# A change to a kernel

A Trainium2 kernel in Tile for eight cores. Each change is traced through the code before it is run; then its result is given, and at the end why.

## The inputs

From the reference program:

~~~python
kernel_name = 'mk_adaln_d1_jaxref_r4_297c4b'
~~~

The reference program's inputs, by name, type and shape, before any split over the cores:

~~~text
L0_attn_hidden_states: bfloat16 [2, 2048, 256]
L0_attn_ln_gamma: bfloat16 [256]
L0_attn_ln_beta: bfloat16 [256]
L0_attn_W_qkv: bfloat16 [768, 256]
L0_attn_b_qkv: bfloat16 [768]
L0_attn_W_out: bfloat16 [256, 256]
L0_attn_b_out: bfloat16 [256]
L0_ffn_gate_w: bfloat16 [8, 256]
L0_ffn_gate_b: bfloat16 [8]
L0_ffn_w1: bfloat16 [8, 256, 256]
L0_ffn_b1: bfloat16 [8, 256]
L0_ffn_w2: bfloat16 [8, 256, 256]
L0_ffn_b2: bfloat16 [8, 256]
L0_ffn_w3: bfloat16 [8, 256, 256]
L0_ffn_b3: bfloat16 [8, 256]
L0_c: bfloat16 [2, 256]
L0_wmod: bfloat16 [256, 1536]
~~~

## The kernel

This version passes the check below.

~~~python
import numpy as np
import concourse.bass as bass
import concourse.tile as tile
from concourse import mybir
from concourse.libnrt import (
    PhysicalAddress,
    get_dma_mask_from_physical,
    logical_to_physical_core_id,
)
from concourse.masks import make_identity
F32 = mybir.dt.float32
BF = mybir.dt.bfloat16
U32 = mybir.dt.uint32
ALU = mybir.AluOpType
ACTF = mybir.ActivationFunctionType
ET = mybir.EngineType
EPS = 1e-5
VW = 17
SLOT = 1024 + 4 * 16 * VW
BLOCKS = [(0, 0, 128), (1, 0, 128), (2, 0, 128), (3, 0, 64), (3, 64, 64)]
TORD = (0, 2, 1, 3)
RATE = 0.58
def input_shard_spec():
    return {
        "L0_attn_hidden_states": ("core_a", ("core_b", "hbm"), None),
        "L0_c": ("core_a", None),
    }
def _phys(arm, r):
    chip = arm.logical - arm.logical % 8
    return logical_to_physical_core_id(chip + r, arm.node_id_4, trn_type="TRN2")
def _engines(mask, n, taken=0):
    mine = [e for e in range(16) if (mask & ~taken) >> e & 1][:n]
    assert len(mine) == n
    return sum(1 << e for e in mine)
def kernel(tc, ins, outs):
    nc = tc.nc
    V, S, P, T = nc.vector, nc.scalar, nc.gpsimd, nc.tensor
    g = lambda n: ins["L0_" + n]
    x_d, c_d, wmod_d = g("attn_hidden_states"), g("c"), g("wmod")
    out_d = outs[0]
    nb = len(BLOCKS)
    with (
        tc.sbuf_pool(name="sb", bufs=1) as sb,
        tc.sbuf_pool(name="wk", bufs=2) as wk,
        tc.psum_pool(name="ps", bufs=1) as ps,
    ):
        rot = [6, 7]
        def bank(k, shape, dt=F32, name="bk"):
            return ps.tile(shape, dt, offset=2048 * k, name=name)
        def otile(shape, dt=F32):
            rot.append(rot.pop(0))
            return bank(rot[-1], shape, dt, "o")
        res = sb.tile([128, 4, 256], BF, name="res")
        gbuf = sb.tile([128, 4, 8, 256], BF, name="gbuf")
        rslow = sb.tile([128, 4, 256], BF, name="rslow")
        gslow = sb.tile([128, 4, 8, 256], BF, name="gslow")
        rall = sb.tile([128, 4, 17], F32, name="rall")
        flag = sb.tile([128, 2], BF, name="flag")
        gflag = sb.tile([128, 8, 2], BF, name="gflag")
        ok = sb.tile([1, 1], mybir.dt.int32, name="ok")
        cc = sb.tile([128, 2], BF, name="cc")
        nc.scalar.dma_start(out=cc[:], in_=c_d[0].rearrange("(c p) -> p c", p=128))
        xt = sb.tile([128, 4, 256], BF, name="xt")
        xv = x_d[0].rearrange("(t p) f -> p t f", p=128)
        nc.sync.dma_start(out=xt[:, 0:2], in_=xv[:, 0:2])
        wm = sb.tile([128, 2, 512], BF, name="wm")
        wm2 = sb.tile([128, 2, 1024], BF, name="wm2")
        wmv = wmod_d[:, :].rearrange("(c p) n -> p c n", p=128)
        nc.sync.dma_start(out=wm[:], in_=wmv[:, :, 0:512])
        nc.sync.dma_start(out=xt[:, 2:4], in_=xv[:, 2:4])
        wqkv = sb.tile([128, 6, 256], BF, name="wqkv")
        nc.sync.dma_start(out=wqkv[:], in_=g("attn_W_qkv")[:, :].rearrange("(n p) f -> p n f", p=128))
        pcol = sb.tile([128, 10], BF, name="pcol")
        nc.sync.dma_start(out=pcol[:, 0:2], in_=g("attn_ln_gamma")[:].rearrange("(c p) -> p c", p=128))
        nc.sync.dma_start(out=pcol[:, 2:4], in_=g("attn_ln_beta")[:].rearrange("(c p) -> p c", p=128))
        nc.sync.dma_start(out=pcol[:, 4:10], in_=g("attn_b_qkv")[:].rearrange("(c p) -> p c", p=128))
        tab = np.zeros((128, 14), np.float32)
        par = (np.arange(128) // 16) % 2
        tab[:, 0] = 0.25 * (par == 0)
        tab[:, 1] = 0.25 * (par == 1)
        tab[:, 2:10] = np.arange(8)
        for r in range(4):
            tab[32 * r : 32 * r + 32, 10 + r] = 1.0
        tab_d = nc.inline_tensor(tab)
        ct = sb.tile([128, 14], F32, name="ct")
        nc.sync.dma_start(ct[:], tab_d[:])
        nc.sync.dma_start(out=wm2[:], in_=wmv[:, :, 512:1536])
        wo = sb.tile([128, 2, 256], BF, name="wo")
        nc.sync.dma_start(out=wo[:], in_=g("attn_W_out")[:, :].rearrange("(n p) f -> p n f", p=128))
        rows = sb.tile([24, 256], BF, name="rows")
        nc.sync.dma_start(out=rows[0:8, :], in_=g("ffn_gate_w")[:, :])
        nc.sync.dma_start(out=rows[8:16, :], in_=g("ffn_b1")[:, :])
        nc.sync.dma_start(out=rows[16:24, :], in_=g("ffn_b2")[:, :])
        bo = sb.tile([128, 256], BF, name="bo")
        nc.sync.dma_start(out=bo[:], in_=g("attn_b_out")[:].partition_broadcast(128))
        gateb = sb.tile([128, 8], BF, name="gateb")
        nc.sync.dma_start(out=gateb[:], in_=g("ffn_gate_b")[:].partition_broadcast(128))
        brow = sb.tile([128, 2, 2, 128], BF, name="brow")
        nc.gpsimd.memset(brow[:], 0.0)
        for l, nm in enumerate(("ffn_b1", "ffn_b2")):
            for o in range(2):
                nc.sync.dma_start(out=brow[4 * o : 4 * o + 4, l],
                                  in_=g(nm)[:, o * 128 : o * 128 + 128].rearrange("(p j) f -> j p f", p=2))
        b3 = sb.tile([8, 256], BF, name="b3")
        nc.sync.dma_start(out=b3[:], in_=g("ffn_b3")[:, :])
        w1 = sb.tile([128, 8, 2, 256], BF, name="w1")
        w2 = sb.tile([128, 8, 2, 256], BF, name="w2")
        w3 = sb.tile([128, 8, 2, 256], BF, name="w3")
        order = tc.manual_schedule(engines={ET.PE, ET.Activation, ET.DVE, ET.Pool})
        order.__enter__()
        warm = sb.tile([128, 1], F32, name="warm")
        V.memset(warm[:], 0.0)
        S.activation(warm[:], warm[:], ACTF.Exp)
        negsel = sb.tile([128, 16], F32, name="negsel")
        nhalf = sb.tile([128, 4], F32, name="nhalf")
        V.memset(nhalf[:], -0.5)
        idb = sb.tile([128, 128], BF, name="idb")
        make_identity(nc, idb[:])
        kv0 = sb.tile([128, SLOT], BF, name="kv0")
        kvr = [sb.tile([128, SLOT], BF, name=f"kvr{d}") for d in range(3)]
        def vslot(t):
            return t[:, 1024:SLOT].rearrange("p (t h e) -> p t h e", t=4, h=16)
        P.memset(vslot(kv0)[:, :, :, 16:17], 1.0)
        idf = sb.tile([128, 128], F32, name="idf")
        make_identity(nc, idf[:])
        def rstd(dst, var, sl=slice(0, 128)):
            n = dst.shape[1]
            P.tensor_scalar(dst, var, EPS, None, op0=ALU.add)
            P.tensor_tensor(dst, dst, nhalf[sl, 0:n], op=ALU.pow)
        mv = sb.tile([128, 4, 2], F32, name="mv")
        rs = sb.tile([128, 4], F32, name="rs")
        def ln_stats(dst_mv, src):
            st = wk.tile([128, 6], F32, name="st", bufs=4)
            V.bn_stats(out=st[:], in_=src)
            V.bn_aggr(out=dst_mv, in_=st[:])
        for t in range(2):
            ln_stats(mv[:, t, :], xt[:, t, :])
        rstd(rs[:, 0:2], mv[:, 0:2, 1])
        nm1 = sb.tile([128, 1], F32, name="nm1")
        P.tensor_scalar(nm1[:], mv[:, 1, 0:1], rs[:, 1:2], -1.0, op0=ALU.mult, op1=ALU.mult)
        ex = sb.tile([128, 2], F32, name="ex")
        S.activation(ex[:], cc[:], ACTF.Exp, scale=-1.0)
        V.tensor_scalar(ex[:], ex[:], 1.0, None, op0=ALU.add)
        V.reciprocal(ex[:], ex[:])
        sbc = sb.tile([128, 2, 2, 128], BF, name="sbc")
        V.tensor_tensor(sbc[:, 0], ex[:].unsqueeze(2).to_broadcast([128, 2, 128]),
                        cc[:].unsqueeze(2).to_broadcast([128, 2, 128]), op=ALU.mult)
        shi = sbc[:, 0, :, 0]
        for t in range(2, 4):
            ln_stats(mv[:, t, :], xt[:, t, :])
        rstd(rs[:, 2:4], mv[:, 2:4, 1])
        colsa = sb.tile([128, 10], F32, name="colsa")
        V.tensor_copy(colsa[:], pcol[:])
        sa = sb.tile([128, 256], F32, name="sa")
        c1 = sb.tile([128, 256], F32, name="c1")
        pms = [bank(6, [128, 256], name="pm"), bank(7, [128, 256], name="pm")]
        for half in (1, 0):
            for k in range(2):
                T.matmul(pms[half][:], lhsT=sbc[:, 0, k, :], rhs=wm[:, k, half * 256 : half * 256 + 256], start=k == 0, stop=k == 1)
        n1 = sb.tile([128, 256], F32, name="n1")
        S.activation(n1[:], xt[:, 1, :], ACTF.Identity, bias=nm1[:], scale=rs[:, 1:2])
        V.tensor_scalar(c1[:], pms[1][:], 1.0, None, op0=ALU.add)
        S.copy(sa[:], pms[0][:])
        wT = sb.tile([128, 2, 768], BF, name="wT")
        wTr = sb.tile([128, 2, 512], BF, name="wTr")
        pw = [bank(c, [128, 768], BF, "pw") for c in range(2)]
        for c in range(2):
            for n in range(6):
                T.transpose(pw[c][:, n * 128 : n * 128 + 128], wqkv[:, n, c * 128 : c * 128 + 128], idb[:])
        for c in range(2):
            S.activation(wT[:, c, :], pw[c][:], ACTF.Copy, scale=colsa[:, c : c + 1])
        for c in range(2):
            S.copy(wTr[:, c, 0:256], pw[c][:, 0:256])
        h = sb.tile([128, 4, 256], F32, name="h")
        ys = sb.tile([128, 4, 256], BF, name="ys")
        xnT = sb.tile([128, 2, 4, 128], BF, name="xnT")
        qp = sb.tile([128, 2, 4, 2, 128], BF, name="qp")
        qz = [sb.tile([128, 4, 2, 2, 128], BF, name=f"qz{t}") for t in range(4)]
        bqc = sb.tile([128, 2], F32, name="bqc")
        mv2s, rs2s, nm2s = {}, {}, {}
        def stats(t):
            tmp = wk.tile([128, 256], F32, name="tmp")
            V.scalar_tensor_tensor(tmp[:], xt[:, t, :], mv[:, t, 0:1], c1[:], op0=ALU.subtract, op1=ALU.mult)
            V.scalar_tensor_tensor(h[:, t, :], tmp[:], rs[:, t : t + 1], sa[:], op0=ALU.mult, op1=ALU.add)
        def stats2(t):
            mv2s[t] = mv2 = wk.tile([128, 2], F32, name="mv2", bufs=4)
            rs2s[t] = rs2 = wk.tile([128, 1], F32, name="rs2", bufs=4)
            nm2s[t] = nm2 = wk.tile([128, 1], F32, name="nm2", bufs=4)
            ln_stats(mv2[:], h[:, t, :])
            V.tensor_scalar(rs2[:], mv2[:, 1:2], EPS, None, op0=ALU.add)
            P.tensor_tensor(rs2[:], rs2[:], nhalf[:, 0:1], op=ALU.pow)
            if t < 3:
                P.tensor_scalar(nm2[:], mv2[:, 0:1], rs2[:], -1.0, op0=ALU.mult, op1=ALU.mult)
        def norm2(t):
            if t < 3:
                S.activation(ys[:, t, :], h[:, t, :], ACTF.Identity, bias=nm2s[t][:], scale=rs2s[t][:])
            else:
                V.tensor_scalar(ys[:, t, :], h[:, t, :], mv2s[t][:, 0:1], rs2s[t][:], op0=ALU.subtract, op1=ALU.mult)
        turned = {}
        def turn(t):
            turned[t] = pt = bank(2 if t == 0 else 7, [128, 256], BF, "pt")
            for c in range(2):
                T.transpose(pt[:, c * 128 : c * 128 + 128], ys[:, t, c * 128 : c * 128 + 128], idb[:])
        def x_evac(t):
            V.tensor_copy(xnT[:, :, t, :], turned[t][:].rearrange("p (c q) -> p c q", c=2))
        def q_mm(t, pq):
            for n in range(2):
                for c in range(2):
                    T.matmul(pq[:, n * 128 : n * 128 + 128], lhsT=wT[:, c, n * 128 : n * 128 + 128],
                             rhs=xnT[:, c, t, :], start=c == 0, stop=c == 1)
        def q_evac(t, pq):
            for n in range(2):
                V.scalar_tensor_tensor(
                    qp[:, n, t], pq[:, n * 128 : n * 128 + 128].unsqueeze(1).to_broadcast([128, 2, 128]),
                    bqc[:, n : n + 1], ct[:, 0:2].unsqueeze(2).to_broadcast([128, 2, 128]),
                    op0=ALU.add, op1=ALU.mult)
        pkvs = {}
        def proj(t):
            if t == 0:
                pkvs["q"] = pq = bank(4, [128, 256], name="pq")
                q_mm(0, pq[:])
            if t == 0:
                pk, pv = bank(3, [128, 256], name="pk")[:], bank(5, [128, 256], name="pv")[:]
            else:
                pkv = bank((0, 5, 6, 6)[t], [128, 512], name="pkv")
                pk, pv = pkv[:, 0:256], pkv[:, 256:512]
            pkvs[t] = pk, pv
            for n in range(2):
                for c in range(2):
                    T.matmul(pk[:, n * 128 : n * 128 + 128], lhsT=wT[:, c, 256 + n * 128 : 384 + n * 128],
                             rhs=xnT[:, c, t, :], start=c == 0, stop=c == 1)
            for c in range(2):
                T.matmul(pv, lhsT=xnT[:, c, t, :], rhs=wT[:, c, 512:768], start=c == 0, stop=c == 1)
        def k_evac(t):
            (S.copy if t == 0 else V.tensor_copy)(kv0[:, 0:1024].rearrange("p (n q) -> p n q", n=2)[:, :, t * 128 : t * 128 + 128],
                          pkvs[t][0].rearrange("p (n q) -> p n q", n=2))
        def v_evac(t):
            (S.copy if t < 1 else V.tensor_copy)(
                vslot(kv0)[:, t, :, 0:16], pkvs[t][1].rearrange("p (h d) -> p h d", h=16))
        cctx = tc.collective(replica_groups=[list(range(8))], shared_outs=[k[:] for k in kvr] + [gbuf[:], gslow[:], gflag[:]], sems=5 + nb)
        cx = cctx.__enter__()
        def send():
            for arm in tc.SwitchCoreId([ET.Pool]):
                me = arm.logical % 8
                taken = 0
                for d in range(1, 4):
                    ph = _phys(arm, me ^ d)
                    m = _engines(get_dma_mask_from_physical(arm.pa.phys, ph), 5, taken)
                    taken |= m
                    pa = PhysicalAddress.from_phys(ph)
                    cx.remote_dma_fused([bass.RemoteDMATransfer(
                        dma_engine_mask=m, srcs=[kv0[:]],
                        dsts=[bass.Dst(kvr[d - 1][:], rid=pa.rid, pnc=pa.pnc, write_sem=cx.sems[d - 1].sem)])])
            for d in range(3):
                cx.wait_inc(cx.sems[d], 5, acquire=[kvr[d][:]])
        def slot(kt):
            return kv0[:] if kt < 4 else kvr[kt // 4 - 1][:]
        def kslot(n, kt):
            j = TORD[kt % 4]
            return slot(kt)[:, n * 512 + j * 128 : n * 512 + j * 128 + 128]
        cols = sb.tile([128, 2, 24], F32, name="cols")
        ga = sb.tile([128, 256], F32, name="ga")
        gb = sb.tile([128, 256], F32, name="gb")
        gbb = sb.tile([128, 256], BF, name="gbb")
        modc = sb.tile([128, 4], F32, name="modc")
        woT = sb.tile([128, 2, 256], BF, name="woT")
        boe = sb.tile([128, 256], F32, name="boe")
        base = sb.tile([128, 4, 256], F32, name="base")
        wtmp = sb.tile([128, 4, 2, 2, 32], BF, name="wtmp")
        ind = sb.tile([128, 8, 64], BF, name="ind")
        ones = sb.tile([128, 128], BF, name="ones")
        def setup():
            for w, nm in ((w1, "ffn_w1"), (w2, "ffn_w2"), (w3, "ffn_w3")):
                P.tensor_copy(w[0:1, 0, 0, 0:1], kvr[0][0:1, 0:1])
                nc.sync.dma_start(out=w[:], in_=g(nm)[:, :, :].rearrange("e (c p) o -> p e c o", p=128))
            sf = sb.tile([128, 2], F32, name="sf")
            V.tensor_tensor(sf[:], ex[:], cc[:], op=ALU.mult)
            V.tensor_tensor(sbc[:, 1], sf[:].unsqueeze(2).to_broadcast([128, 2, 128]), sbc[:, 0], op=ALU.subtract)
            for t in range(4):
                if t:
                    pq = otile([128, 256])
                    q_mm(t, pq[:])
                    q_evac(t, pq[:])
                    yield 0.8, -9
                for r in range(4):
                    V.tensor_scalar(qz[t][:, r], qp[:, :, t], ct[:, 10 + r : 11 + r], None, op0=ALU.mult)
                spread.add(t)
                yield 0.8, -9
            pm2 = otile([128, 2, 256])
            for i, off in enumerate((0, 768)):
                for k in range(4):
                    T.matmul(pm2[:, i], lhsT=sbc[:, k // 2, k % 2, :], rhs=wm2[:, k % 2, off : off + 256], start=k == 0, stop=k == 3)
            src = wk.tile([128, 2, 256], F32, name="gsrc", bufs=1)
            V.tensor_copy(src[:], pm2[:])
            sg = wk.tile([128, 2, 256], F32, name="sg", bufs=1)
            V.tensor_scalar(sg[:], src[:], 0.0, 2.0, op0=ALU.is_ge, op1=ALU.mult)
            V.tensor_scalar(sg[:], sg[:], -1.0, None, op0=ALU.add)
            V.scalar_tensor_tensor(src[:], src[:], -1.0, src[:], op0=ALU.mult, op1=ALU.max)
            for i, dst in enumerate((ga, gb)):
                V.scalar_tensor_tensor(dst[:], src[:, i], 0.25, sg[:, i], op0=ALU.max, op1=ALU.mult)
            yield 1.2, 0.3
            pv = otile([128, 2, 256], BF)
            for c in range(2):
                for n in range(2):
                    T.transpose(pv[:, c, n * 128 : n * 128 + 128], wqkv[:, 4 + n, c * 128 : c * 128 + 128], idb[:])
            V.tensor_copy(wTr[:, :, 256:512], pv[:])
            yield 1.2, 0.3
            woN = sb.tile([128, 2, 256], BF, name="woN")
            pw = otile([128, 2, 256], BF)
            for c in range(2):
                for n in range(2):
                    T.transpose(pw[:, c, n * 128 : n * 128 + 128], wo[:, n, c * 128 : c * 128 + 128], idb[:])
            V.tensor_copy(woN[:], pw[:])
            for i in range(4):
                V.tensor_copy(wtmp[:, i], wo[:, i % 2, :].rearrange("o (t r e) -> o r t e", t=2, r=4)[:, 2 * (i // 2) : 2 * (i // 2) + 2])
            yield 1.2, 0.3
            pbv = otile([128, 2])
            for n in range(2):
                for c in range(2):
                    T.matmul(pbv[:, n : n + 1], lhsT=wTr[:, c, 256 + n * 128 : 384 + n * 128], rhs=pcol[:, 2 + c : 3 + c],
                             start=c == 0, stop=c == 1)
            bvc = sb.tile([128, 2], F32, name="bvc")
            V.tensor_tensor(bvc[:], pbv[:], colsa[:, 8:10], op=ALU.add)
            bvb = sb.tile([128, 2, 128], BF, name="bvb")
            V.tensor_copy(bvb[:], bvc[:].unsqueeze(2).to_broadcast([128, 2, 128]))
            yield 0.6, -9
            pb = otile([128, 256])
            for c in range(2):
                T.matmul(pb[:], lhsT=bvb[:, c, :], rhs=woN[:, c, :], start=c == 0, stop=c == 1)
            V.tensor_tensor(boe[:], pb[:], bo[:], op=ALU.add)
            for t in range(4):
                P.tensor_tensor(base[:, t, :], h[:, t, :], boe[:], op=ALU.add)
                P.tensor_tensor(base[:, t, :], base[:, t, :], ga[:], op=ALU.mult)
                P.tensor_tensor(base[:, t, :], base[:, t, :], xt[:, t, :], op=ALU.add)
            yield 0.6, -9
            pw = otile([128, 2, 256], BF)
            for c in range(2):
                for n in range(2):
                    T.transpose(pw[:, c, n * 128 : n * 128 + 128], wtmp[:, 2 * c + n].rearrange("p a b c -> p (a b c)"), idb[:])
            V.tensor_tensor(woT[:], pw[:], ga[:].unsqueeze(1).to_broadcast([128, 2, 256]), op=ALU.mult)
            yield 0.6, -9
            pt = otile([128, 2, 24], BF)
            for c in range(2):
                T.transpose(pt[:, c, :], rows[:, c * 128 : c * 128 + 128], idb[0:24, 0:24])
            V.tensor_copy(cols[:], pt[:])
            yield 0.6, -9
            pc = otile([128, 4])
            for j in range(4):
                off = 256 + 128 * j
                for k in range(2):
                    T.matmul(pc[:, j : j + 1], lhsT=wm2[:, k, off : off + 128], rhs=shi[:, k : k + 1], start=k == 0, stop=k == 1)
            V.tensor_copy(modc[:, 0:2], pc[:, 0:2])
            V.tensor_scalar(modc[:, 2:4], pc[:, 2:4], 1.0, None, op0=ALU.add)
            V.tensor_copy(gbb[:], gb[:])
            V.tensor_copy(ind[:], idb[:, 0:8].unsqueeze(2).to_broadcast([128, 8, 64]))
            V.memset(ones[:], 1.0)
            V.tensor_tensor(b3[:], b3[:], gbb[0:8], op=ALU.mult)
            yield 0.6, -9
            for e in range(8):
                V.tensor_tensor(w3[:, e], w3[:, e], gbb[:].unsqueeze(1).to_broadcast([128, 2, 256]), op=ALU.mult)
                yield 0.6, -9
        sent = []
        def flush_out(b):
            blk, p0, nq = BLOCKS[b]
            od = out_d[:, :, :].rearrange("a (r b p) f -> b p (a r) f", r=4, p=128)
            nc.sync.dma_start(out=od[blk][p0 : p0 + nq], in_=gbuf[p0 : p0 + nq, blk])
        tail = []
        def finish(b):
            if slow:
                return
            blk, p0, nq = BLOCKS[b]
            sl = slice(p0, p0 + nq)
            sent.append(cx.remote_dma_broadcast_einops(
                gbuf[sl, blk], res[sl, blk, :], remote_sem=cx.sems[3 + b], repeat="R p f -> S p R f"))
            if b:
                flush_out(b - 1)
            cx.wait_inc(cx.sems[3 + b], sent[b], acquire=[gbuf[sl, blk]])
        slow = []
        def guard():
            cl = wk.tile([128, 68], F32, name="cl", bufs=1)
            flat = rall[:].rearrange("p a b -> p (a b)")
            c2 = wk.tile([128, 68], F32, name="c2", bufs=1)
            P.tensor_scalar(cl[:], flat, 1e-33, None, op0=ALU.is_ge)
            P.tensor_scalar(c2[:], flat, 1e30, None, op0=ALU.is_le)
            P.tensor_tensor(c2[:], cl[:], c2[:], op=ALU.mult)
            return c2
        def guard2(c2):
            V.tensor_reduce(flag[:, 0:1], c2[:], axis=mybir.AxisListType.X, op=ALU.min)
            P.tensor_copy(flag[:, 1:2], flag[:, 0:1])
            fsent = cx.remote_dma_broadcast_einops(
                gflag[:], flag[:], remote_sem=cx.sems[3 + nb], repeat="R p f -> S p R f")
            cx.wait_inc(cx.sems[3 + nb], fsent, acquire=[gflag[:]])
        def verdict():
            pf = otile([1, 16])
            T.matmul(pf[:], lhsT=ones[:, 0:1], rhs=gflag[:].rearrange("p a b -> p (a b)"), start=True, stop=True)
            okf = wk.tile([1, 1], F32, name="okf", bufs=1)
            V.tensor_reduce(okf[:], pf[:], axis=mybir.AxisListType.X, op=ALU.min)
            V.tensor_scalar(ok[:], okf[:], 127.5, None, op0=ALU.is_ge)
        def redo():
            slow.append(True)
            V.tensor_scalar(negsel[:], idb[:, 0:16], -1.0, None, op0=ALU.mult)
            V.tensor_tensor(negsel[:], negsel[:], idb[:, 16:32], op=ALU.subtract)
            nonlocal ctx
            for b, (t, p0, nq) in enumerate(BLOCKS):
                ctx = bank(5, [128, 512], name="ctx")
                V.memset(ctx[:], 0.0)
                sl = slice(p0, p0 + nq)
                m = wk.tile([128, 16], F32, name="rowmax")
                part = wk.tile([128, 4], F32, name="part")
                for hd in range(16):
                    n, r, par_ = hd // 8, hd % 8 // 2, hd % 2
                    for s in range(4):
                        sp = bank(s, [128, 512], name="smax")
                        T.matmul(sp[sl], lhsT=qz[t][:, r, n, par_, sl], rhs=slot(4 * s)[:, n * 512 : n * 512 + 512],
                                 start=True, stop=True)
                        V.tensor_reduce(part[sl, s : s + 1], sp[sl], axis=mybir.AxisListType.X, op=ALU.max)
                    V.tensor_reduce(m[sl, hd : hd + 1], part[sl], axis=mybir.AxisListType.X, op=ALU.max)
                mp = wk.tile([128, 128], BF, name="mparts")
                V.memset(mp[:], 0.0)
                V.tensor_copy(mp[sl, 0:16], m[sl])
                V.tensor_tensor(m[sl], m[sl], mp[sl, 0:16], op=ALU.subtract)
                V.tensor_copy(mp[sl, 16:32], m[sl])
                mt = otile([128, 128], BF)
                T.transpose(mt[:], mp[:], idb[:])
                mz = wm2[:].rearrange("p a (b c) -> p (a b) c", c=128)
                for hd in range(16):
                    V.tensor_scalar(mz[:, hd, 0:nq], mt[:, sl], negsel[:, hd : hd + 1], None, op0=ALU.mult)
                for kt in range(16):
                    pts = []
                    for r in range(4):
                        sp = bank(r, [128, 4 * nq], name="sslow")
                        for n in range(2):
                            T.matmul(sp[:, n * 2 * nq : (n + 1) * 2 * nq].rearrange("p (a q) -> p a q", a=2),
                                     lhsT=kslot(n, kt), rhs=qz[t][:, r, n, :, sl], start=True, stop=False)
                            T.matmul(sp[:, n * 2 * nq : (n + 1) * 2 * nq].rearrange("p (a q) -> p a q", a=2),
                                     lhsT=ones[:], rhs=mz[:, 8 * n + 2 * r : 8 * n + 2 * r + 2, 0:nq], start=False, stop=True)
                        pt = wk.tile([128, 1536], BF, name="pt", bufs=6)
                        S.activation(pt[:, 0 : 4 * nq], sp[:], ACTF.Exp)
                        pts.append(pt)
                    for r in range(4):
                        for ii in range(4):
                            hd = 8 * (ii // 2) + 2 * r + ii % 2
                            T.matmul(ctx[32 * ii : 32 * ii + VW, r * nq : r * nq + nq],
                                     lhsT=vslot(slot(kt))[:, TORD[kt % 4], hd, :], rhs=pts[r][:, ii * nq : ii * nq + nq],
                                     start=kt == 0 and r == 0, stop=kt == 15, skip_group_check=True)
                for _ in post(b):
                    pass
                for _ in side.pop():
                    pass
            inc = 0
            for blk in range(4):
                inc += cx.remote_dma_broadcast_einops(
                    gslow[:, blk], rslow[:, blk, :], remote_sem=cx.sems[4 + nb], repeat="R p f -> S p R f")
            cx.wait_inc(cx.sems[4 + nb], inc, acquire=[gslow[:]])
            od = out_d[:, :, :].rearrange("a (r b p) f -> b p (a r) f", r=4, p=128)
            for blk in range(4):
                nc.sync.dma_start(out=od[blk], in_=gslow[:, blk])
        def post(b):
            blk, p0, nq = BLOCKS[b]
            sl = slice(p0, p0 + nq)
            cT = wk.tile([128, 4, 128], BF, name="cT")
            src = ctx[:, 0 : 4 * nq].rearrange("p (r q) -> p r q", r=4)
            V.tensor_copy(cT[:, :, 0:nq], src)
            yield 0.7, 0.3
            tp = otile([128, 16, 32], BF)
            for r in range(4):
                T.transpose(tp[sl, 4 * r : 4 * r + 4, :].rearrange("p a b -> p (a b)"), cT[:, r, 0:nq], idb[:])
            rden = rall[:, blk, 0:16]
            V.reciprocal(rden[sl], tp[sl, :, 16])
            cn = wk.tile([128, 16, 16], BF, name="cn")
            V.tensor_tensor(cn[sl], tp[sl, :, 0:16], rden[sl].unsqueeze(2).to_broadcast([nq, 16, 16]), op=ALU.mult)
            yield 0.6, 0.5
            tp2 = otile([128, 2, 128], BF)
            cnf = cn[sl].rearrange("p a b -> p (a b)")
            for c in range(2):
                T.transpose(tp2[:, c, 0:nq], cnf[:, c * 128 : c * 128 + 128], idb[sl, sl])
            cnT = wk.tile([128, 2, 128], BF, name="cnT")
            V.tensor_copy(cnT[:, :, 0:nq], tp2[:, :, 0:nq])
            yield 0.2, 0.5
            ao = otile([128, 256])
            for c in range(2):
                T.matmul(ao[sl], lhsT=cnT[:, c, 0:nq], rhs=woT[:, c, :], start=c == 0, stop=c == 1)
            x1 = wk.tile([128, 256], F32, name="x1", bufs=4)
            V.tensor_tensor(x1[sl], ao[sl], base[sl, blk, :], op=ALU.add)
            mv = wk.tile([128, 2], F32, name="mvp")
            st = wk.tile([128, 6], F32, name="stp")
            V.bn_stats(out=st[sl], in_=x1[sl])
            V.bn_aggr(out=mv[sl], in_=st[sl])
            rs = rall[:, blk, 16:17]
            V.tensor_scalar(rs[sl], mv[sl, 1:2], EPS, None, op0=ALU.add)
            P.tensor_tensor(rs[sl], rs[sl], nhalf[sl, 0:1], op=ALU.pow)
            yield 1.2, 1.4
            if b == nb - 1 and not slow:
                c2 = guard()
            z = wk.tile([128, 256], F32, name="z")
            V.tensor_scalar(z[sl], x1[sl], mv[sl, 0:1], rs[sl], op0=ALU.subtract, op1=ALU.mult)
            h2f = wk.tile([128, 2, 128], F32, name="h2f")
            h2 = wk.tile([128, 2, 128], BF, name="h2", bufs=4)
            for c in range(2):
                zt = otile([128, 128])
                T.transpose(zt[:, 0:nq], z[sl, c * 128 : c * 128 + 128], idf[sl, sl])
                V.tensor_scalar(h2f[:, c, 0:nq], zt[:, 0:nq], modc[:, 2 + c : 3 + c], modc[:, c : c + 1],
                                op0=ALU.mult, op1=ALU.add)
            V.tensor_copy(h2[:, :, 0:nq], h2f[:, :, 0:nq])
            yield 1.2, 0.9
            cw = wk.tile([128, 8], F32, name="cw", bufs=4)
            cwT = wk.tile([8, 128], BF, name="cwT", bufs=4)
            cwd = wk.tile([128, 8, 64], BF, name="cwd", bufs=2) if nq == 64 else None
            side.append(ffn(b, h2, x1, cw, cwT, cwd))
            yield 0, 0
            def gate():
                lgp = otile([128, 8])
                for c in range(2):
                    T.matmul(lgp[sl], lhsT=h2f[:, c, 0:nq], rhs=cols[:, c, 0:8], start=c == 0, stop=c == 1)
                lg = wk.tile([128, 8], F32, name="lg")
                V.tensor_tensor(lg[sl], lgp[sl], gateb[sl], op=ALU.add)
                mx = wk.tile([128, 8], F32, name="mx")
                V.max(out=mx[sl], in_=lg[sl])
                ix = wk.tile([128, 8], U32, name="ix")
                V.max_index(out=ix[sl], in_max=mx[sl], in_values=lg[sl])
                ixf = wk.tile([128, 2], F32, name="ixf")
                V.tensor_copy(ixf[sl], ix[sl, 0:2])
                nm = wk.tile([128, 1], F32, name="nm")
                V.tensor_scalar(nm[sl], mx[sl, 0:1], -1.0, None, op0=ALU.mult)
                pe = wk.tile([128, 8], F32, name="pe")
                den = wk.tile([128, 1], F32, name="den")
                S.activation(pe[sl], lg[sl], ACTF.Exp, bias=nm[sl], accum_out=den[sl])
                return pe, den, ixf
            def gate2(pe, den, ixf):
                V.reciprocal(den[sl], den[sl])
                m2 = wk.tile([128, 8], F32, name="m2")
                P.tensor_scalar(cw[sl], ct[sl, 2:10], ixf[sl, 0:1], pe[sl, 0:1], op0=ALU.is_equal, op1=ALU.mult)
                P.tensor_scalar(m2[sl], ct[sl, 2:10], ixf[sl, 1:2], pe[sl, 1:2], op0=ALU.is_equal, op1=ALU.mult)
                cwb = wk.tile([128, 8], BF, name="cwb")
                P.tensor_tensor(cw[sl], cw[sl], m2[sl], op=ALU.add)
                P.tensor_scalar(cw[sl], cw[sl], den[sl], None, op0=ALU.mult)
                P.tensor_copy(cwb[sl], cw[sl])
                return cwb
            def bias3(cwb):
                cwp = otile([8, 128], BF)
                T.transpose(cwp[:, 0:nq], cwb[sl], idb[sl, sl])
                V.tensor_copy(cwT[:, 0:nq], cwp[:, 0:nq])
            if b == nb - 1 and not slow:
                guard2(c2)
            gt = gate()
            yield 0.9, 1.5
            cwb = gate2(*gt)
            if nq == 64:
                V.tensor_tensor(cwd[sl], cw[sl].unsqueeze(2).to_broadcast([64, 8, 64]),
                                idb[sl, sl].unsqueeze(1).to_broadcast([64, 8, 64]), op=ALU.mult)
            yield 0.1, 1.0
            bias3(cwb)
            yield 0.2, 0
        def ffn(b, h2, x1, cw, cwT, cwd):
            blk, p0, nq = BLOCKS[b]
            sl = slice(p0, p0 + nq)
            acc = wk.tile([128, 256], F32, name="acc", bufs=2)
            ep = 256 // nq
            count = [0]
            def layer(p, w, src, bcol):
                po = otile([128, ep, 2, nq])
                for j in range(ep):
                    for o in range(2):
                        for c in range(2):
                            T.matmul(po[:, j, o, :], lhsT=w[:, p * ep + j, c, o * 128 : o * 128 + 128],
                                     rhs=src(j)[:, c, 0:nq], start=c == 0, stop=c == 1)
                dst = wk.tile([128, ep, 2, nq], BF, name="hid", bufs=6)
                count[0] += 1
                for j in range(ep):
                    for o in range(2):
                        bias = cols[:, o, bcol + p * ep + j : bcol + p * ep + j + 1]
                        if tail and count[0] % 2:
                            S.activation(dst[:, j, o, :], po[:, j, o, :], ACTF.Relu, bias=bias)
                        else:
                            V.tensor_scalar(dst[:, j, o, :], po[:, j, o, :], bias, 0.0, op0=ALU.add, op1=ALU.max)
                return dst
            def layer3(e, srcs):
                po = otile([128, 2, 256])
                for j in range(2):
                    for c in range(2):
                        T.matmul(po[sl, j], lhsT=srcs[j][:, c, :], rhs=w3[:, e + j, c, :], start=c == 0, stop=c == 1)
                for j in range(2):
                    dst = (rslow if slow else res)[sl, blk, :] if e + j == 7 else acc[sl]
                    V.scalar_tensor_tensor(dst, po[sl, j], cw[sl, e + j : e + j + 1], acc[sl], op0=ALU.mult, op1=ALU.add)
            def layer_m(p, w, l, src):
                po = otile([128, 2, 4, 64])
                flat = po[:].rearrange("p a b c -> p (a b c)")
                T.matmul(flat, lhsT=brow[:, l, p, :], rhs=ind[:].rearrange("p a b -> p (a b)"), start=True, stop=False)
                for j in range(4):
                    for o in range(2):
                        for c in range(2):
                            T.matmul(po[:, o, j, :], lhsT=w[:, p * 4 + j, c, o * 128 : o * 128 + 128],
                                     rhs=src(j)[:, c, 0:64], start=False, stop=(j, o, c) == (3, 1, 1))
                return po, wk.tile([128, 2, 4, 64], BF, name="hidm", bufs=6)
            h1, hh2 = {}, {}
            if nq == 64:
                assert tail
                for p in range(2):
                    po, h1[p] = layer_m(p, w1, 0, lambda j: h2[:])
                    S.activation(h1[p][:], po[:], ACTF.Relu)
                    yield 0, 0
                pcw = bank(4 if p0 else 3, [128, 8, 64], name="pcw")
                T.matmul(pcw[:].rearrange("p a b -> p (a b)"), lhsT=ones[sl, :], rhs=cwd[sl].rearrange("p a b -> p (a b)"),
                         start=True, stop=True)
                cwbc = wk.tile([128, 8, 64], BF, name="cwbc")
                S.copy(cwbc[:], pcw[:])
                yield 0, 0
                pz = bank(5 if p0 else 2, [128, 256], name="pz")
                for p in range(2):
                    po, hh2[p] = layer_m(p, w2, 1, lambda j: h1[p][:, :, j])
                    V.scalar_tensor_tensor(
                        hh2[p][:].rearrange("p o j t -> p o (j t)"), po[:].rearrange("p o j t -> p o (j t)"), 0.0,
                        cwbc[:, 4 * p : 4 * p + 4].rearrange("p j t -> p (j t)").unsqueeze(1).to_broadcast([128, 2, 256]),
                        op0=ALU.max, op1=ALU.mult)
                    yield 0, 0
                T.matmul(pz[sl], lhsT=cwT[:, 0:nq], rhs=b3[:], start=True, stop=False)
                for p in range(2):
                    for j in range(4):
                        for c in range(2):
                            T.matmul(pz[sl], lhsT=hh2[p][:, c, j, :], rhs=w3[:, 4 * p + j, c, :],
                                     start=False, stop=(p, j, c) == (1, 3, 1))
                    yield 0, 0
                V.tensor_tensor((rslow if slow else res)[sl, blk, :], pz[sl], x1[sl], op=ALU.add)
                finish(b)
                return
            np_ = 8 // ep
            for p in range(np_ + 2):
                if p < np_:
                    h1[p] = layer(p, w1, lambda j: h2[:], 8)
                    yield 1.04, -9
                if 1 <= p < np_ + 1:
                    hh2[p - 1] = layer(p - 1, w2, lambda j: h1[p - 1][:, j], 16)
                    yield 1.04, -9
                if p == 2:
                    pz = otile([128, 256])
                    T.matmul(pz[sl], lhsT=cwT[:, 0:nq], rhs=b3[:], start=True, stop=True)
                    V.tensor_tensor(acc[sl], pz[sl], x1[sl], op=ALU.add)
                if 2 <= p:
                    for k in range(0, ep, 2):
                        layer3((p - 2) * ep + k, [hh2[p - 2][:, k], hh2[p - 2][:, k + 1]])
                        yield 0.9, -9
            finish(b)
        jobs = []
        for b, (t, p0, nq) in enumerate(BLOCKS):
            w = 128 // nq
            jobs += [(b, tuple(range(kt, kt + w)), r) for kt in range(0, 16, w) for r in range(4)]
        units = []
        for b in range(nb):
            mine = [j for j in jobs if j[0] == b]
            while mine:
                n = 2 if len(units) % 2 or len(mine) in (2, 4) else 3
                units.append(mine[:n])
                mine = mine[n:]
        spread = set()
        side, chain = [setup()], []
        def qk(u, js, dense):
            sp = bank(3 * (u % 2), [128, 1024 if u % 2 else 1536], name="sp")
            cur = [[] for _ in js]
            for jj, (b, kts, r) in enumerate(js):
                t, p0, nq = BLOCKS[b]
                for k, kt in enumerate(kts):
                    for n in range(2):
                        o = jj * 512 + k * 4 * nq + n * 2 * nq
                        dst = sp[:, o : o + 2 * nq].rearrange("p (a q) -> p a q", a=2)
                        if dense and t in spread:
                            cur[jj].append((dst, kslot(n, kt), qz[t][:, r, n, :, p0 : p0 + nq]))
                        else:
                            cur[jj].append((dst, kslot(n, kt)[32 * r : 32 * r + 32, :],
                                            qp[32 * r : 32 * r + 32, n, t, :, p0 : p0 + nq]))
            for m in range(max(len(c) for c in cur)):
                for c in cur:
                    if m < len(c):
                        T.matmul(c[m][0], lhsT=c[m][1], rhs=c[m][2], start=True, stop=True)
            return sp
        def pvm(js, pt):
            for jj, (b, kts, r) in enumerate(js):
                t, p0, nq = BLOCKS[b]
                for k, kt in enumerate(kts):
                    for ii in range(4):
                        hd = 8 * (ii // 2) + 2 * r + ii % 2
                        o = jj * 512 + k * 4 * nq + ii * nq
                        T.matmul(ctx[32 * ii : 32 * ii + VW, r * nq : r * nq + nq],
                                 lhsT=vslot(slot(kt))[:, TORD[kt % 4], hd, :], rhs=pt[:, o : o + nq],
                                 start=kt == 0 and r == 0, stop=kt == 15, skip_group_check=True)
                if kts[-1] == 15 and r == 3:
                    gen = post(b)
                    chain.append(gen)
                    advance(gen, chain)
                    return True
        ready, clock = {}, {"t": 0.0, "dve": 0.0}
        def advance(gen, queue):
            w = next(gen, None)
            if w is None:
                queue.remove(gen)
                return False
            cost, lat = w
            clock["dve"] = max(clock["dve"], clock["t"] + 0.3) + cost
            ready[gen] = clock["dve"] + lat
            return True
        clock["c"] = 0.0
        def step():
            if chain and ready.get(chain[0], 0) <= clock["t"]:
                advance(chain[0], chain)
            setting = side and side[0].__name__ == "setup"
            clock["c"] = min(clock["c"] + (1.0 if setting else RATE), 2.0)
            if side and ready.get(side[0], 0) <= clock["t"] and clock["c"] >= 1.0:
                clock["c"] -= 1.0
                if not advance(side[0], side) and side:
                    advance(side[0], side)
        pend = []
        def unit(u):
            js = units[u]
            dense = u % 2 == 1 or not side or side[0].__name__ == "setup"
            sp = qk(u, js, dense)
            pt = wk.tile([128, 1536], BF, name="pt", bufs=6)
            n = 512 * len(js)
            S.activation(pt[:, 0:n], sp[:, 0:n], ACTF.Exp)
            if u % 2 == 0 and u > 4:
                while len(pend) > 1:
                    if pvm(*pend.pop(0)):
                        break
                clock["t"] += 0.6
            if u > 3:
                step()
            clock["t"] += 0.44 * n / 512 + 0.05 - (0.6 if u % 2 == 0 and u > 4 else 0)
            pend.append((js, pt))
        pb0 = bank(7, [128, 2], name="pb0")
        stats(0)
        P.tensor_tensor(n1[:], n1[:], c1[:], op=ALU.mult)
        stats2(0)
        P.tensor_tensor(h[:, 1, :], n1[:], sa[:], op=ALU.add)
        stats(2)
        stats2(2)
        stats(3)
        norm2(0)
        turn(0)
        for n in range(2):
            for c in range(2):
                T.matmul(pb0[:, n : n + 1], lhsT=wTr[:, c, n * 128 : n * 128 + 128], rhs=pcol[:, 2 + c : 3 + c],
                         start=c == 0, stop=c == 1)
        x_evac(0)
        stats2(1)
        V.tensor_tensor(bqc[:], pb0[:], colsa[:, 4:6], op=ALU.add)
        proj(0)
        norm2(2)
        turn(2)
        q_evac(0, pkvs["q"][:])
        x_evac(2)
        k_evac(0)
        norm2(1)
        v_evac(0)
        stats2(3)
        proj(2)
        unit(0)
        turn(1)
        x_evac(1)
        k_evac(2)
        v_evac(2)
        proj(1)
        norm2(3)
        unit(1)
        k_evac(1)
        v_evac(1)
        turn(3)
        x_evac(3)
        proj(3)
        k_evac(3)
        v_evac(3)
        send()
        ctx = bank(5, [128, 512], name="ctx")
        V.memset(ctx[:], 0.0)
        for u in range(2, len(units)):
            unit(u)
        for p in pend:
            pvm(*p)
        rot[:] = [6, 7, 0, 1]
        tail.append(True)
        while chain or side:
            for queue in (chain, side):
                for gen in queue[:2] if queue is chain else queue[:1]:
                    advance(gen, queue)
        verdict()
        order.__exit__(None, None, None)
        okv = nc.values_load(ok[0:1, 0:1], min_val=0, max_val=1)
        with tc.If(okv == 0) as cmp:
            redo()
        with cmp.Else():
            flush_out(nb - 1)
        cctx.__exit__(None, None, None)
~~~

## The check

Each version is built for the chip and then run in the instruction-level simulator with its race detector on. The run must end, and the outputs must be finite and agree with the reference within bounds. A version can fail by a data race, a semaphore race, a deadlock, NaN or inf, wrong values, a read of memory that it has not written, or a refusal by the build. The simulator fills memory that was never written with NaN and refuses most reads of bytes that still belong to an earlier tile. Tile gives a tile its slot at its first write; tiles of one tag take their slots in the order in which the code first writes them, while other ready work may be reordered; a deadlock over slots is found when the kernel is built.

## Change 1, to the kernel above

~~~diff
--- before.py
+++ after.py
@@ -19,7 +19,7 @@
 SLOT = 1024 + 4 * 16 * VW
 BLOCKS = [(0, 0, 128), (1, 0, 128), (2, 0, 128), (3, 0, 64), (3, 64, 64)]
 TORD = (0, 2, 1, 3)
-RATE = 0.58
+RATE = 0.75
 def input_shard_spec():
     return {
         "L0_attn_hidden_states": ("core_a", ("core_b", "hbm"), None),
@@ -376,6 +376,7 @@
                 flush_out(b - 1)
             cx.wait_inc(cx.sems[3 + b], sent[b], acquire=[gbuf[sl, blk]])
         slow = []
+        gated = set()
         def guard():
             cl = wk.tile([128, 68], F32, name="cl", bufs=1)
             flat = rall[:].rearrange("p a b -> p (a b)")
@@ -507,6 +508,7 @@
             cwT = wk.tile([8, 128], BF, name="cwT", bufs=4)
             cwd = wk.tile([128, 8, 64], BF, name="cwd", bufs=2) if nq == 64 else None
             side.append(ffn(b, h2, x1, cw, cwT, cwd))
+            ready[side[-1]] = clock["dve"] + 0.8
             yield 0, 0
             def gate():
                 lgp = otile([128, 8])
@@ -550,6 +552,7 @@
                                 idb[sl, sl].unsqueeze(1).to_broadcast([64, 8, 64]), op=ALU.mult)
             yield 0.1, 1.0
             bias3(cwb)
+            gated.add((bool(slow), b))
             yield 0.2, 0
         def ffn(b, h2, x1, cw, cwT, cwd):
             blk, p0, nq = BLOCKS[b]
@@ -599,6 +602,8 @@
                     po, h1[p] = layer_m(p, w1, 0, lambda j: h2[:])
                     S.activation(h1[p][:], po[:], ACTF.Relu)
                     yield 0, 0
+                while (bool(slow), b) not in gated:
+                    yield 0, -9
                 pcw = bank(4 if p0 else 3, [128, 8, 64], name="pcw")
                 T.matmul(pcw[:].rearrange("p a b -> p (a b)"), lhsT=ones[sl, :], rhs=cwd[sl].rearrange("p a b -> p (a b)"),
                          start=True, stop=True)
@@ -631,10 +636,13 @@
                 if 1 <= p < np_ + 1:
                     hh2[p - 1] = layer(p - 1, w2, lambda j: h1[p - 1][:, j], 16)
                     yield 1.04, -9
+                while (bool(slow), b) not in gated:
+                    yield 0, -9
                 if p == 2:
                     pz = otile([128, 256])
                     T.matmul(pz[sl], lhsT=cwT[:, 0:nq], rhs=b3[:], start=True, stop=True)
                     V.tensor_tensor(acc[sl], pz[sl], x1[sl], op=ALU.add)
+                    yield 0.5, -9
                 if 2 <= p:
                     for k in range(0, ep, 2):
                         layer3((p - 2) * ep + k, [hh2[p - 2][:, k], hh2[p - 2][:, k + 1]])
@@ -689,6 +697,7 @@
                     return True
         ready, clock = {}, {"t": 0.0, "dve": 0.0}
         def advance(gen, queue):
+            print("STEP", round(clock["t"],2), round(clock["dve"],2), gen.__name__, clock.get("n"))
             w = next(gen, None)
             if w is None:
                 queue.remove(gen)
@@ -698,11 +707,15 @@
             ready[gen] = clock["dve"] + lat
             return True
         clock["c"] = 0.0
-        def step():
+        def chain_step():
             if chain and ready.get(chain[0], 0) <= clock["t"]:
                 advance(chain[0], chain)
+        def ffn_active():
+            return side and side[0].__name__ == "ffn" and ready.get(side[0], 0) <= clock["t"]
+        def step(u):
+            chain_step()
             setting = side and side[0].__name__ == "setup"
-            clock["c"] = min(clock["c"] + (1.0 if setting else RATE), 2.0)
+            clock["c"] = min(clock["c"] + (1.0 if setting or u >= 84 else RATE), 2.0)
             if side and ready.get(side[0], 0) <= clock["t"] and clock["c"] >= 1.0:
                 clock["c"] -= 1.0
                 if not advance(side[0], side) and side:
@@ -710,18 +723,20 @@
         pend = []
         def unit(u):
             js = units[u]
-            dense = u % 2 == 1 or not side or side[0].__name__ == "setup"
+            dense = not ffn_active() and u % 4 != 2
             sp = qk(u, js, dense)
             pt = wk.tile([128, 1536], BF, name="pt", bufs=6)
             n = 512 * len(js)
             S.activation(pt[:, 0:n], sp[:, 0:n], ACTF.Exp)
+            if u > 3:
+                chain_step()
             if u % 2 == 0 and u > 4:
                 while len(pend) > 1:
                     if pvm(*pend.pop(0)):
                         break
                 clock["t"] += 0.6
             if u > 3:
-                step()
+                step(u)
             clock["t"] += 0.44 * n / 512 + 0.05 - (0.6 if u % 2 == 0 and u > 4 else 0)
             pend.append((js, pt))
         pb0 = bank(7, [128, 2], name="pb0")
@@ -774,6 +789,7 @@
         for p in pend:
             pvm(*p)
         rot[:] = [6, 7, 0, 1]
+        print("TAILSIDE", len(chain), len(side), clock)
         tail.append(True)
         while chain or side:
             for queue in (chain, side):
~~~

### Trace

1. The diff, in order.
 - `RATE` goes from 0.58 to 0.75. It touches emission pacing only.
 - `gated` is a new Python set.
 - `post` sets `ready[side[-1]]` right after `side.append(ffn(...))`.
 - `post` adds `(bool(slow), b)` to `gated` after `bias3`.
 - `ffn` gains a spin `while (bool(slow), b) not in gated: yield 0, -9` before `pcw` (half blocks) and in each trip of the `p` loop (full blocks), plus a yield after `acc` is seeded. Tiles nearby are `cw`, `cwT`, `cwd`, `acc`, `pz`.
 - Two `print` lines are added.
 - `chain_step` and `ffn_active` are new, and `step(u)` uses rate 1.0 from u = 84.
 - `unit` has a new `dense` rule and an extra `chain_step()` between the Exp and `pvm`.

2. Names and prints. `ready` and `clock` are bound in `kernel` before the first `unit` call, and `post` first runs inside `pvm`, so the closure finds them. `clock.get("n")` gives None and prints. `ffn_active` returns `[]` for an empty `side`, and `not []` is True. These close.

3. Can the spin run for ever while the kernel is traced? In the main loop each `unit` from u = 4 still calls `chain_step`, and in the tail `while chain or side` advances `chain[:2]` before `side[:1]`. A post ends after a fixed number of yields, and `gated.add` precedes its last one. In `redo`, `slow.append(True)` makes the key `(True, b)`. `for _ in post(b): pass` exhausts the post before `side.pop()` is walked, so the key is present. The spin is finite.

4. Units and blocks. Blocks 0 to 2 have 64 jobs each, dealt 3, 2, ... with a final 2, 2: 26 units each, so units 0-25, 26-51 and 52-77. Block 3 has 32 jobs: six 3+2 pairs and a 2, giving 78-90. Block 4 runs from 91 to 103. `pvm` is drained at even u, leaving one pending. Block 0 closes at u=28, block 1 at 54, block 2 at 80 (then `break`, pending 78 and 79), and block 3 at 92.

5. Does the faster pace reach `assert tail` in a half-block `ffn` before `tail.append(True)`? That is the sharp question, because `if not advance(side[0], side) and side` starts the next generator when one ends.
 A full-block `ffn` has ep=2 and np_=4. Its yields are 1, 2, 4, 3, 2, 1 = 13 with the new one, so the 14th advance finishes it.
 For block 2, take t=0 at u=80, with 1.37 per even and 0.93 per odd unit. Post stages fall near t = 0, 1.37, 2.9, 4.6, then about 7.5 to 8.3, and the append at about 10.6 to 11.5, which is u=89 or 90. The gate follows, then `gate2` near u=92-94, then `bias3` near u=94-96.
 One side advance is possible per unit. The first is real, and the following ones spin until `gated`. From u=94 to u=103 at most ten more real advances fit, eleven in all, below 14.

6. Does a backlog change that? `ffn(0)` is appended near u=37-38. With c at its cap of 2.0 and then 0.75 per unit, 14 real advances plus about three spins end near u=58. `ffn(1)`, 26 units later, ends near u=84, before `ffn(2)` exists. `ffn(3)` is appended only after post(2) leaves `chain[0]`, and it stands behind an unfinished `ffn(2)` until the loop ends. The assert holds with three advances or more to spare.

7. Setup pacing: `setting` keeps 1.0 per unit from u=4, and `setup` needs 24 advances (7 for q/qz, 8 more to the end of `modc`, 8 for `w3`, then the end). Post(0) starts at u=28 and needs `woT` only in its fourth stage. An `ffn` stands behind `setup` in `side`, so `w3` is scaled before any `layer3`. This rate is what it was.

8. The new `dense` rule. At units 0 and 1 `spread` is empty, so the `qp` branch is used regardless. The dense branch requires `t in spread`, and `spread.add(t)` follows all four `qz[t]` writes. In the other branch, `qp[:, :, 0]` is written by `q_evac` before unit 0, and `qp[:, :, t]` for t = 1 to 3 by `q_evac` during setup, finished before block 1 starts at u=26. Both branches compute the same scores, since `qz` is `qp` masked to 32 rows.

9. Could odd units with row tiles collide in PSUM? The Trainium skill's PSUM page warns that different row tiles must not write one bank at the same time. In `qk` each job has its own 512 fp32 columns, that is one 2 KiB bank, and one `r`. A two-job odd unit uses banks 3 and 4; a three-job even unit uses 0, 1, 2. Within a bank every matmul has the same row group. The next use of that bank, two units later, is a new `sp` tile, after the Exp that read the old one. `ctx` is in bank 5 and `otile` in banks 6 and 7. No pair shares a bank.

10. The extra `chain_step` before `pvm`. `post` reads `ctx` only in its first stage, which `pvm` itself advances at once, before the next block's matmuls with `start=True`. Later stages use `otile`, each read in its own stage before the yield. Live `pt` tiles: at u=82 pending 78-81 plus 82 is five, under `bufs=6`.

11. The new yields in `ffn`. `pz` is read into `acc` before the added yield, so no rotating bank is held across it. `acc` is seeded before the first `layer3`. `cwT` and `cw` are written in `gate2` and `bias3`, which `gated` now places earlier in emission. `cwd` is written in the stage before. `hid` with six slots: the seventh write reuses `h1[0]`, whose readers are already emitted. In the half blocks, `pcw` and `pz` use banks 2-5, after the last `sp`; `ctx` in bank 5 is copied to `cT` by post(4)'s first stage, emitted from the pend drain.

12. Remote traffic: `finish` runs in `ffn` order 0..4, each sending before it waits, and `guard2` sends before its wait. The pacing does not depend on the core, so all eight cores emit the same order. `guard` reads `rall` after post(3), which stays ahead of post(4) in `chain`.

13. Weighing: the changes move emission order and choose between two equal score paths. The riskiest new access is the `cwT`/`cw` read under a faster pace, closed by `while (bool(slow), b) not in gated`. The nearest build hazard, `assert tail`, is missed by the count in step 5. The forecast is a pass.

Verdict before the run: it passes the check (chance of passing: 86 in 100).

### Result

The version passed the check.

## Why change 1 passed

A near version read memory that it had not written, or went out of bounds:

~~~text
concourse.bass_interp.WorkerFailure: Worker process crashed during simulation: 1 (exit code 1), 2 (exit code 1), 3 (exit code 1), 4 (exit code 1), 5 (exit code 1), 6 (exit code 1), 7 (exit code 1), 8 (exit code 1)
Worker 1 raised RuntimeError: Attempt to read data for sbuf tensor cwT_4292 (id: 257) accessed memory that's uninitialized
(The other workers' errors are in this exception's `raised`, and on stderr.)
~~~

From that version to this one:

~~~diff
--- before.py
+++ after.py
@@ -377,4 +377,5 @@
             cx.wait_inc(cx.sems[3 + b], sent[b], acquire=[gbuf[sl, blk]])
         slow = []
+        gated = set()
         def guard():
             cl = wk.tile([128, 68], F32, name="cl", bufs=1)
@@ -552,4 +553,5 @@
             yield 0.1, 1.0
             bias3(cwb)
+            gated.add((bool(slow), b))
             yield 0.2, 0
         def ffn(b, h2, x1, cw, cwT, cwd):
@@ -601,4 +603,6 @@
                     S.activation(h1[p][:], po[:], ACTF.Relu)
                     yield 0, 0
+                while (bool(slow), b) not in gated:
+                    yield 0, -9
                 pcw = bank(4 if p0 else 3, [128, 8, 64], name="pcw")
                 T.matmul(pcw[:].rearrange("p a b -> p (a b)"), lhsT=ones[sl, :], rhs=cwd[sl].rearrange("p a b -> p (a b)"),
@@ -633,4 +637,6 @@
                     hh2[p - 1] = layer(p - 1, w2, lambda j: h1[p - 1][:, j], 16)
                     yield 1.04, -9
+                while (bool(slow), b) not in gated:
+                    yield 0, -9
                 if p == 2:
                     pz = otile([128, 256])
~~~

`ffn(b, ...)` is queued in `side` before `post(b)` has emitted `gate`, `gate2` and `bias3`. Its seed `T.matmul(pz[sl], lhsT=cwT[:, 0:nq], ...)` reads `cwT`, and `layer3` reads `cw`. Only `bias3` writes `cwT`, through `V.tensor_copy(cwT[:, 0:nq], cwp[:, 0:nq])`. Both generators are walked by a Python clock, so the order in which writer and reader are emitted hangs on pacing. In the passing kernel above, the pace under `RATE = 0.58` protected that order; no line stated it.

The near version, without `gated`, stopped with `cwT_4292` "accessed memory that's uninitialized": a reader was emitted with no earlier write for Tile to order it after. The message does not name the instruction. The full-block seed at `p == 2` is the likely one.

The change makes the order a condition. `gated.add((bool(slow), b))` follows `bias3(cwb)`, and `while (bool(slow), b) not in gated: yield 0, -9` stands before the seed and before every `layer3`. Once the write is emitted first, Tile's dependency tracking orders the read after it.

The spin ends while the kernel is traced. `chain_step` and the tail loop keep advancing `post`, which needs nothing from `ffn`. In `redo`, `post(b)` is exhausted before `side.pop()` is walked, and the key carries `bool(slow)`. The rule comes from the code and the check's text.

On a chip. No chip run of this version is shown, and a pass in the simulator leaves that open.

The trace in hindsight. The forecast was right. Steps 3 and 11 decided it: the spin is finite, and `cwT`, `cw` and their readers are emitted in order. Step 13 names the same access and the line that closes it. Step 10's five `pt` tiles at u=82 are not the peak: at u=6 units 0 to 5 are still pending, so the seventh `pt` waits for a slot that `pvm` of unit 0, emitted later in that same unit, frees; the kernel above does the same. Recounted: 26 units for each full block, 78-90 and 91-103 for the halves; posts begun at u=28, 54, 80 and 92; 13 yields in a full `ffn`; 24 advances of `setup`. The clock times in steps 5 and 6 are estimates, and the pass settles their open doubt: `assert tail` did not fire. The near run shows that the order rests on `gated` and not on the `ready` line, which both versions hold. Whether the run entered `redo` is not shown.

To carry over. When a change repaces interleaved emission generators, check for each tile passed between them that the write is emitted before the read by a stated condition, not by the pace, and that any spin on that condition ends in every driving loop.
